# Expert feed-forward phase: token-row gathers run one slot further ahead, with the prologue, semaphore counts and loop tail adjusted to match

A Trainium2 kernel in raw Bass, reviewed for correctness before it was run.

## The reference

~~~python
import numpy as np
import jax
import jax.numpy as jnp
def _softmax(x, axis=-1):
    return jax.nn.softmax(x, axis=axis)
def _gelu(x):
    return jax.nn.gelu(x, approximate=True)
def _silu(x):
    return jax.nn.silu(x)
def _sigmoid(x):
    return jax.nn.sigmoid(x)
def _layernorm(x, axis=-1, eps=1e-05):
    m = jnp.mean(x, axis=axis, keepdims=True)
    v = jnp.var(x, axis=axis, keepdims=True)
    return (x - m) / jnp.sqrt(v + eps)
def _scatter_add(tgt, idx, src, axis=0):
    return tgt.at[idx].add(src)
def _segment_sum(src, seg, n):
    return jax.ops.segment_sum(src, seg, n)
kernel_name = 'mk_adj_ffn_d2_adj_r2_b4b8c9'
def setup_inputs(seed: int=0):
    np.random.seed(seed)
    _w = jnp.asarray
    def _rec_inputs():
        import jax
        import jax.numpy as jnp
        _gk = jax.random.key(seed)
        x = -0.0002928 + 1 * jax.random.normal(jax.random.fold_in(_gk, 1), (4096, 256), jnp.float32)
        _w = (1.0 + jnp.arange(4096, dtype=jnp.float32)) ** (-0.5)
        _w = _w / _w.mean()
        _pij = jnp.clip(0.00195312 * _w[:, None] * _w[None, :], 0.0, 1.0)
        _a = jax.random.uniform(jax.random.fold_in(_gk, 2), (4096, 4096)) < _pij
        _a = jnp.logical_or(_a, jnp.eye(4096, dtype=bool))
        _af = _a.astype(jnp.float32)
        adj = _af
        return (x, adj)
    x, adj = _rec_inputs()
    def _L0_gnn_setup():
        import jax, jax.numpy as jnp
        import numpy as np
        N = 4096
        F_IN = 256
        F_OUT = 256
        DENSITY = 0.01
        key = jax.random.key(seed)
        k_x, k_adj, k_w, k_b = jax.random.split(key, 4)
        input_features = jax.random.normal(k_x, (N, F_IN), dtype=jnp.float32)
        adj = (jax.random.uniform(k_adj, (N, N)) < DENSITY).astype(jnp.float32)
        idx = jnp.arange(N)
        adj = adj.at[idx, idx].set(1.0)
        W = jax.random.normal(k_w, (F_IN, F_OUT), dtype=jnp.float32) / np.sqrt(F_IN)
        b = jax.random.normal(k_b, (F_OUT,), dtype=jnp.float32) * 0.01
        return {'input_features': input_features, 'adj': adj, 'W': W, 'b': b}
    _L0_gnn_all = _L0_gnn_setup()
    _L0_gnn_in = {k: v for k, v in _L0_gnn_all.items() if k in ('W', 'b')}
    del _L0_gnn_all
    def _L0_ffn_setup():
        import jax, jax.numpy as jnp
        import numpy as np
        D_MODEL, D_FF, N_EXPERTS, TOP_K = (256, 1024, 8, 2)
        key = jax.random.key(seed)
        ks = jax.random.split(key, 7)
        B, S = (2, 1024)
        x = jax.random.normal(ks[0], (B, S, D_MODEL), dtype=jnp.float32)
        s1 = 1.0 / np.sqrt(D_MODEL)
        s2 = 1.0 / np.sqrt(D_FF)
        Wg = jax.random.normal(ks[1], (D_MODEL, N_EXPERTS), dtype=jnp.float32) * s1
        bg = jnp.zeros((N_EXPERTS,), dtype=jnp.float32)
        W1 = jax.random.normal(ks[2], (N_EXPERTS, D_MODEL, D_FF), dtype=jnp.float32) * s1
        b1 = jax.random.normal(ks[3], (N_EXPERTS, D_FF), dtype=jnp.float32) * s1
        W2 = jax.random.normal(ks[4], (N_EXPERTS, D_FF, D_MODEL), dtype=jnp.float32) * s2
        b2 = jax.random.normal(ks[5], (N_EXPERTS, D_MODEL), dtype=jnp.float32) * s2
        return {'x': x, 'Wg': Wg, 'bg': bg, 'W1': W1, 'b1': b1, 'W2': W2, 'b2': b2}
    _L0_ffn_all = _L0_ffn_setup()
    _L0_ffn_in = {k: v for k, v in _L0_ffn_all.items() if k in ('Wg', 'bg', 'W1', 'b1', 'W2', 'b2')}
    del _L0_ffn_all
    def _L1_gnn_setup():
        import jax, jax.numpy as jnp
        import numpy as np
        AVG_DEG = 32
        key = jax.random.key(seed)
        k1, k2, k3 = jax.random.split(key, 3)
        N, D_IN, D_OUT = (4096, 256, 256)
        x = jax.random.normal(k1, (N, D_IN), dtype=jnp.float32)
        u = jax.random.uniform(k2, (N, N), dtype=jnp.float32)
        A = (u < AVG_DEG / (2.0 * N)).astype(jnp.float32)
        A = A + A.T
        A = jnp.clip(A, 0.0, 1.0) * (1.0 - jnp.eye(N, dtype=jnp.float32))
        W = jax.random.normal(k3, (D_OUT, D_IN), dtype=jnp.float32) * (1.0 / np.sqrt(D_IN))
        b = jnp.zeros((D_OUT,), dtype=jnp.float32)
        return {'x': x, 'A': A, 'W': W, 'b': b}
    _L1_gnn_all = _L1_gnn_setup()
    _L1_gnn_in = {k: v for k, v in _L1_gnn_all.items() if k in ('W', 'b')}
    del _L1_gnn_all
    def _L1_ffn_setup():
        import jax, jax.numpy as jnp
        import numpy as np
        MARK_AX = 0
        OPCODE_BASE = 16
        OP_SHL = OPCODE_BASE + 23
        OP_SHR = OPCODE_BASE + 24
        ALU_LO = 64
        ALU_HI = 80
        AX_CARRY_LO = 96
        OUTPUT_LO = 128
        OUTPUT_HI = 144
        B, SEQ, D = (8, 16384, 256)
        key = jax.random.key(seed)
        ks = jax.random.split(key, 6)
        x = jax.random.uniform(ks[0], (B, SEQ, D), dtype=jnp.float32) * 0.4
        mark = (jax.random.uniform(ks[1], (B, SEQ)) < 0.75).astype(jnp.float32)
        op_sel = jax.random.randint(ks[2], (B, SEQ), 0, 3)
        lo = jax.random.randint(ks[3], (B, SEQ), 0, 16)
        hi = jax.random.randint(ks[4], (B, SEQ), 0, 16)
        sa = jax.random.randint(ks[5], (B, SEQ), 0, 16)
        oh = lambda idx: jax.nn.one_hot(idx, 16, dtype=jnp.float32)
        x = x.at[..., MARK_AX].set(mark)
        x = x.at[..., OP_SHL].set((op_sel == 1).astype(jnp.float32))
        x = x.at[..., OP_SHR].set((op_sel == 2).astype(jnp.float32))
        x = x.at[..., ALU_LO:ALU_LO + 16].set(oh(lo))
        x = x.at[..., ALU_HI:ALU_HI + 16].set(oh(hi))
        x = x.at[..., AX_CARRY_LO:AX_CARRY_LO + 16].set(oh(sa))
        return {'x_bd': x}
    _L1_ffn_all = _L1_ffn_setup()
    _L1_ffn_in = {k: v for k, v in _L1_ffn_all.items() if k in ()}
    del _L1_ffn_all
    return {'x': x, 'adj': adj, 'L0_gnn_W': _L0_gnn_in['W'], 'L0_gnn_b': _L0_gnn_in['b'], 'L0_ffn_Wg': _L0_ffn_in['Wg'], 'L0_ffn_bg': _L0_ffn_in['bg'], 'L0_ffn_W1': _L0_ffn_in['W1'], 'L0_ffn_b1': _L0_ffn_in['b1'], 'L0_ffn_W2': _L0_ffn_in['W2'], 'L0_ffn_b2': _L0_ffn_in['b2'], 'L1_gnn_W': _L1_gnn_in['W'], 'L1_gnn_b': _L1_gnn_in['b']}
def reference(x, adj, L0_gnn_W, L0_gnn_b, L0_ffn_Wg, L0_ffn_bg, L0_ffn_W1, L0_ffn_b1, L0_ffn_W2, L0_ffn_b2, L1_gnn_W, L1_gnn_b):
    import jax
    import jax.numpy as jnp
    def _L0_gnn_ref(input_features, adj, W, b):
        import jax, jax.numpy as jnp
        import numpy as np
        N = 4096
        F_IN = 256
        F_OUT = 256
        DENSITY = 0.01
        A = (adj != 0).astype(input_features.dtype)
        hidden = input_features @ W + b
        deg = jnp.sum(A, axis=0)
        return A @ hidden / deg[:, None]
    def _L0_ffn_ref(x, Wg, bg, W1, b1, W2, b2):
        import jax, jax.numpy as jnp
        import numpy as np
        D_MODEL, D_FF, N_EXPERTS, TOP_K = (256, 1024, 8, 2)
        B, S, D = x.shape
        xt = x.reshape(B * S, D)
        gate_logits = xt @ Wg + bg
        gate_scores = jax.nn.softmax(gate_logits, axis=-1)
        topk_scores, topk_idx = jax.lax.top_k(gate_scores, TOP_K)
        topk_scores = topk_scores / jnp.sum(topk_scores, axis=-1, keepdims=True)
        combine = jnp.sum(jax.nn.one_hot(topk_idx, N_EXPERTS, dtype=xt.dtype) * topk_scores[..., None], axis=1)
        h = jax.nn.gelu(jnp.einsum('td,edf->etf', xt, W1) + b1[:, None, :], approximate=False)
        expert_out = jnp.einsum('etf,efd->etd', h, W2) + b2[:, None, :]
        out = jnp.einsum('te,etd->td', combine, expert_out)
        return out.reshape(B, S, D)
    def _L1_gnn_ref(x, A, W, b):
        import jax, jax.numpy as jnp
        import numpy as np
        AVG_DEG = 32
        N = A.shape[0]
        A_t = A + jnp.eye(N, dtype=A.dtype)
        deg = jnp.sum(A_t, axis=1)
        d_inv_sqrt = jnp.where(deg > 0, jax.lax.rsqrt(deg), 0.0)
        adj_norm = A_t * d_inv_sqrt[:, None] * d_inv_sqrt[None, :]
        h = adj_norm @ x
        out = h @ W.T + b
        return jax.nn.relu(out)
    def _L1_ffn_ref(x_bd):
        import jax, jax.numpy as jnp
        import numpy as np
        MARK_AX = 0
        OPCODE_BASE = 16
        OP_SHL = OPCODE_BASE + 23
        OP_SHR = OPCODE_BASE + 24
        ALU_LO = 64
        ALU_HI = 80
        AX_CARRY_LO = 96
        OUTPUT_LO = 128
        OUTPUT_HI = 144
        B, SEQ, D = (8, 16384, 256)
        hot = x_bd > 0.5
        first16 = lambda off: jnp.argmax(hot[..., off:off + 16], axis=-1).astype(jnp.int32)
        lo = first16(ALU_LO)
        hi = first16(ALU_HI)
        sa = first16(AX_CARRY_LO)
        val = lo + 16 * hi
        shl = jnp.left_shift(val, sa) & 255
        shr = jnp.right_shift(val, sa)
        mark = hot[..., MARK_AX]
        is_shl = hot[..., OP_SHL]
        is_shr = jnp.logical_and(hot[..., OP_SHR], jnp.logical_not(is_shl))
        act_shl = jnp.logical_and(mark, is_shl)
        act_shr = jnp.logical_and(mark, is_shr)
        active = jnp.logical_or(act_shl, act_shr)
        res = jnp.where(act_shl, shl, jnp.where(act_shr, shr, 0))
        res = jnp.clip(res, 0, 255)
        rlo = res & 15
        rhi = res >> 4
        amp = 2.0 * active.astype(x_bd.dtype)
        add_lo = amp[..., None] * jax.nn.one_hot(rlo, 16, dtype=x_bd.dtype)
        add_hi = amp[..., None] * jax.nn.one_hot(rhi, 16, dtype=x_bd.dtype)
        out = x_bd.at[..., OUTPUT_LO:OUTPUT_LO + 16].add(add_lo)
        out = out.at[..., OUTPUT_HI:OUTPUT_HI + 16].add(add_hi)
        return out
    x = x + _L0_gnn_ref(_layernorm(x, axis=-1), adj, L0_gnn_W, L0_gnn_b)
    x = x + _L0_ffn_ref(_layernorm(x, axis=-1)[None], L0_ffn_Wg, L0_ffn_bg, L0_ffn_W1, L0_ffn_b1, L0_ffn_W2, L0_ffn_b2)[0]
    x = x + _L1_gnn_ref(_layernorm(x, axis=-1), adj, L1_gnn_W, L1_gnn_b)
    x = x + _L1_ffn_ref(_layernorm(x, axis=-1)[None])[0]
    return x
_drawn_inputs = setup_inputs
def setup_inputs(seed=0):
    import zlib
    import numpy as np
    out = dict(_drawn_inputs(seed))
    spreads = {'L0_ffn_bg': (0.0, 0.1), 'L1_gnn_b': (0.0, 0.1)}
    factors = {}
    for name, (base, spread) in spreads.items():
        noise = np.random.default_rng([zlib.crc32(name.encode()), seed]).standard_normal(out[name].shape)
        drawn = base * np.exp(spread * noise) if base else spread * noise
        out[name] = jnp.asarray(drawn.astype(out[name].dtype))
    for name, factor in factors.items():
        out[name] = (out[name] * factor).astype(out[name].dtype)
    return out
~~~

## The kernel before

This version passed the check below.

Parts that the change does not touch are left out, as marked.

~~~python
import concourse.bass as bass
from concourse import mybir
P = 128
T = 4096
NT = T // P
D = 256
DC = D // P
F = 1024
FC = F // P
E = 8
G = 8
NG = NT // G
SWEEP = 1024
NS = T // SWEEP
OT = SWEEP // P
RING = 8
NJG = NT // RING
RING2 = 16
EARLY = 4
HALF_SWEEP = 512
IB = SWEEP // HALF_SWEEP
SLOT = 256
SR = SLOT // P
MAX_SLOTS = (2 * T + E * (SLOT - 1)) // SLOT
MAX_PAIRS = (MAX_SLOTS + 1) // 2
BLOCKS = 2 * MAX_PAIRS * SR
WS = 64.0
YS = 256.0
EPS = 1e-5
# ... lines 30 to 33 left out
ALU = mybir.AluOpType
ACT = mybir.ActivationFunctionType
AX = mybir.AxisListType.X
ds = bass.ds
UNITS = 2 * E * DC
W2_UNIT0 = E * DC
LATE_UNIT0 = 28
LATE_ROWS_UNIT = 24
MIDDLE_RING = 4
LAST_SLOT = 2 * MAX_PAIRS
ROW = D + E
HOTS = 4
XN_RING = 8
FLAG = 1.875
SUM_SCALE = 0.25
# ... lines 49 to 61 left out
def program(nc, x, adjT, W0, b0, Wg, bg, W1, b1t, W2, b2, WL, bL, identity, upper, out):
    ln_rows = nc.dram_tensor("ln_rows", [T + P, ROW], F32, kind="Internal").ap()
    x_rows = nc.dram_tensor("x_rows", [T + P, D], F32, kind="Internal").ap()
    end = nc.sbuf_usable_end - 32
    bottom = -(-nc.sbuf_base // 64) * 64
    X_AT = (end - NT * D * 4) // 64 * 64
    W_AT = X_AT + NT * D * 4 - UNITS * 2 * 1024 * 2
    size = {F32: 4, F16: 2, I32: 4, I16: 2}
    class Region:
        def __init__(self, at, top):
            self.at, self.top = at, top
        def __call__(self, name, shape, dt):
# ... lines 74 to 77 left out
            self.at += -(-n // 64) * 64
            assert self.at <= self.top, (name, self.at, self.top)
            return t
    keep = Region(bottom, W_AT)
# ... lines 82 to 115 left out
    dinv = keep("dinv", [P, NT], F32)
    tokens = keep("tokens", [P, BLOCKS + 4 * SR], I32)
    gates = keep("gates", [P, BLOCKS], F32)
    shift1 = gates[:, 0:NT]
# ... lines 120 to 131 left out
    WORK_AT = keep.at
# ... lines 133 to 137 left out
    AFTER_AGG = work.at
    HALF_UNIT = 512
# ... lines 140 to 144 left out
    LATE_AT = W_AT - 16384
    adj_early = [Region(LATE_AT + k * 4096, W_AT)(f"adj_early{k}", [P, SWEEP], F32) for k in range(EARLY)]
    W2_u = W2.rearrange("e (h f p) d -> (e h) p f d", p=P, f=FC // 2)
    pb = [nc.alloc_psum_tensor(f"bank{i}", [P, 512], F32) for i in range(8)]
    sems = {}
    def sem(name):
        if name not in sems:
            sems[name] = nc.alloc_semaphore(name)
# ... lines 153 to 178 left out
    SUM_AT = w.at
# ... lines 180 to 182 left out
    SUMS_END = w.at
# ... lines 184 to 186 left out
    SHARED_AT = w.at
# ... lines 188 to 204 left out
    blk_hot = [w(f"blk_hot{i}", [P, HOTS, BLOCKS], F16) for i in range(2)]
    chosen16 = [w(f"chosen16{k}", [P, NT, E], F16) for k in range(2)]
    mix = w("mix", [P, NT, E], F32)
    running = w("running", [P, NT + 1, E], F32)
    best = [w(f"best{k}", [P, NT], F32) for k in range(2)]
    nearest = w("nearest", [P, NT], F32)
    end_at = w("end_at", [P, E], F32)
    base = w("base", [P, E], F32)
    lack = running[:, :, :].rearrange("p n e -> p (n e)")[:, 0:BLOCKS]
    one = w("one", [P, NT], F32)
    gap = w("gap", [P, NT], F32)
    gap_exp = w("gap_exp", [P, NT], F32)
    blk = w("blk", [P, 2, NT], F32)
    row = w("row", [P, 2, NT], F32)
    logit, key, score = (pb[i][:, 0:NT * E].rearrange("p (n e) -> p n e", e=E) for i in (3, 4, 5))
    count_ps = pb[6][:, 0:P]
    past = pb[6][:, P:P + 2 * MAX_PAIRS * E].rearrange("p (s e) -> p s e", e=E)
    lack_ps = pb[5][:, 0:BLOCKS]
    same_blk = [pb[k][:, 0:HOTS * BLOCKS].rearrange("p (q b) -> p q b", b=BLOCKS) for k in (4, 3)]
    inside = pb[0][:, 0:NT * E].rearrange("p (n e) -> p n e", e=E)
    total = pb[1][:, 0:NT * E].rearrange("p (n e) -> p n e", e=E)
    small = iter(range(0, 512, NT))
    gap_top = pb[7][:, (at := next(small)):at + NT]
    share = [pb[7][:, (at := next(small)):at + NT] for k in range(3)]
    place_f = [pb[7][:, (at := next(small)):at + NT] for k in range(2)]
    place_i = [pb[7][:, (at := next(small)):at + NT].bitcast(I32) for k in range(2)]
    blk_i = [pb[7][:, (at := next(small)):at + NT].bitcast(I32) for k in range(2)]
    need_i = pb[7][:, (at := next(small)):at + E].bitcast(I32)
    need = pb[7][:, (at := next(small)):at + E]
    slots_f = pb[7][:, (at := next(small)):at + 2 * MAX_PAIRS]
    w1_v = w1_flat.rearrange("p (h a t) f -> p a t h f", h=2, t=2)
    weights = [(ident[:, :], identity),
               (w_f[:, 0, :, :], W0.rearrange("(c p) n -> p c n", p=P)),
               (w_f[:, 1, :, :], WL.rearrange("(c p) n -> p c n", p=P)),
               (w0_end[:, :], W0[D - 1:D, :].partition_broadcast(P)),
               (wg_sb[:, :, :], Wg.rearrange("(c p) n -> p c n", p=P)),
               (wg_end[:, :], Wg[D - 1:D, :].partition_broadcast(P))]
    consts = [(before[:, :], upper),
              (bL_all[:, :], bL.rearrange("(a n) -> a n", a=1).partition_broadcast(P)),
              (bg_all[:, :], bg.rearrange("(a n) -> a n", a=1).partition_broadcast(P)),
              (b1_sb[:, :], b1t)]
    x_v = x.rearrange("(n p) d -> p n d", p=P)
    adj_v = adjT.rearrange("(j p) i -> j p i", p=P)
    W1_unit = W1.rearrange("e (c p) f -> (e c) p f", p=P)
    mine = lambda s: pb[4 * (s % 2):4 * (s % 2) + 4]
    other = lambda s: pb[4 * ((s + 1) % 2):4 * ((s + 1) % 2) + 4]
    late = other(NS - 1) + mine(NS - 1)
    LAST = D - 1
    BIG = 3.0e38
    UNIT_AT = {}
    for s, at in ((0, range(5, 30, 8)), (1, range(4, 30, 5)), (2, range(4, 30, 5))):
        for j in at:
            UNIT_AT[s, j] = len(UNIT_AT)
    assert len(UNIT_AT) == W2_UNIT0 and NS == 4 and RING == G
    def unit_out(u, h):
        return w1_v[:, u, h, :, :]
    def unit_in(t):
        return unit_f[t][:, :].rearrange("p (h f) -> p h f", h=2)
    def middle_stage(u):
        return stage[(u - W2_UNIT0) % MIDDLE_RING]
    def place(n):
        return rows_early[:, n % 4, :] if n < NT // 2 else rows_late[:, n - NT // 2, :]
    def out_row(n, first_tile, tiles, table):
        return table[n * P:(n + tiles) * P, :].rearrange("(n p) d -> p n d", p=P)
    def over_tiles(ap):
        return ap.unsqueeze(1).broadcast_to([P, NT, E])
    def over_experts(ap):
        return ap.unsqueeze(2).broadcast_to([P, NT, E])
    AHEAD = 3
    w = Region(WORK_AT, LATE_AT)
    rows = w("rows", [P, SR, ROW], F32)
    rows_end = w.at
    warm_row = Region(WORK_AT + 8192, LATE_AT)("warm_row", [P, D], F32)
    first_tokens = keep("first_tokens", [P, AHEAD * SR], I32)
    def gather(pool, indices, at):
        for r in range(SR):
            pool.indirect_dma_start(rows[:, r, :], None, ln_rows[:, :],
                                    bass.IndirectOffsetOnAxis(ap=indices[:, at + r:at + r + 1], axis=0)
                                    ).then_inc(sem("rows_loaded"), 16)
    XT_FROM, XT_EACH, ROWS_OUT_AT, ROWS_OUT_LAST = 20, 3, 4, 20
    PIECES = ((0, 2), (2, 6), (8, 8), (16, 8), (24, 8))
    with nc.Block() as block:
        @block.sync
        def _(sp):
            def load_unit(u):
                sp.wait_ge(sem("unit_lo"), u + 1)
                sp.dma_start(unit_f[u % 2][:, :], W1_unit[u]).then_inc(sem(f"unit_loaded{u % 2}"), 16)
            for s in range(NS):
                for j in range(NT):
                    sp.wait_ge(sem("adj_used"), s * NT + j + 1)
                    sp.wait_ge(sem("deg_ready"), s * NT + j + 1)
                    sp.dma_start(adj_f[j % RING][:, :], adj_v[j, :, s * SWEEP:(s + 1) * SWEEP]).then_inc(sem(f"adj_full{j % RING}"), 16)
                    if (s, j) == (0, 3):
                        for dst, src in weights:
                            sp.dma_start(dst, src).then_inc(sem("weights_loaded"), 16)
                    if (s, j) in UNIT_AT:
                        load_unit(UNIT_AT[s, j])
                if s == 0:
                    for dst, src in consts:
                        sp.dma_start(dst, src).then_inc(sem("consts_loaded"), 16)
            def store_x1(g):
                sp.wait_ge(sem("x1_ready"), (g + 1) * G)
                sp.dma_start(x_rows[g * G * P:(g + 1) * G * P, :].rearrange("(n p) d -> p n d", p=P), agg[:, g * G:(g + 1) * G, :]
                             ).then_inc(sem("x1_stored"), 16)
            def store_rows(g):
                sp.wait_ge(sem("rows_lo_ready"), (g + 1) * G)
                k = g * G - NT // 2
                sp.dma_start(ln_rows[g * G * P:(g + 1) * G * P, 0:D].rearrange("(n p) d -> p n d", p=P), rows_late[:, k:k + G, :].bitcast(F32)
                             ).then_inc(sem("late_stored"), 16)
            def load_middle_unit(u):
                k = u - W2_UNIT0
                if k >= MIDDLE_RING:
                    sp.wait_ge(sem("middle_lo"), k - MIDDLE_RING + 1)
                sp.dma_start(middle_stage(u)[:, :].rearrange("p (f d) -> p f d", d=D), W2_u[k]
                             ).then_inc(sem(f"middle_loaded{k % MIDDLE_RING}"), 16)
            for k in range(4):
                sp.wait_ge(sem("adj_used"), 3 * NT + 29 + k + RING)
                sp.wait_ge(sem("deg_ready"), 3 * NT + 29 + k + RING)
                load_middle_unit(W2_UNIT0 + k)
            for g in range(2):
                store_x1(g)
            for k in range(4, 6):
                load_middle_unit(W2_UNIT0 + k)
            store_x1(2)
            for k in range(6, 8):
                load_middle_unit(W2_UNIT0 + k)
            store_rows(2)
            store_x1(3)
            for k in range(8, 10):
                load_middle_unit(W2_UNIT0 + k)
            store_rows(3)
            for k in range(2):
                sp.wait_ge(sem(f"early_stored{k}"), 16 * (NT // 8))
            for k in range(UNITS - LATE_UNIT0):
                sp.dma_start(late_stage[k][:, :].rearrange("p (f d) -> p f d", d=D), W2_u[LATE_UNIT0 - W2_UNIT0 + k]
                             ).then_inc(sem("late_loaded"), 16)
            for u in range(W2_UNIT0 + 10, LATE_UNIT0):
# ... lines 342 to 349 left out
        def _(pool):
# ... lines 351 to 363 left out
            def split_row(n):
                pool.wait_ge(sem("hid_hi_ready"), n + 1)
                pool.tensor_tensor(feat0[:, n, 1, 0:LAST], xn_ring[:, n % XN_RING, 0:LAST], feat0[:, n, 0, 0:LAST], ALU.subtract
                                   ).then_inc(sem("hid_lo_ready"), 1)
            pool.sem_inc(sem("hid_lo_ready"), 2)
            for n in range(NT):
                split_row(n)
# ... lines 371 to 424 left out
            pool.wait_ge(sem("tokens_ready"), 1)
            pool.tensor_copy(first_tokens[:, :], tokens[:, 0:AHEAD * SR]).then_inc(sem("token_ready"), 1)
            pool.wait_ge(sem("token_ready"), 1)
            gather(pool, first_tokens, 0)
            pool.wait_ge(sem("warmed"), 16)
        @block.vector
        def _(v):
            v.sem_inc(sem("unit_lo"), 2)
            v.sem_inc(sem("agg_taken"), 4)
            st = Steps(v, sem("v_norm0"))
            var, r, t1, t2, root = norm0
# ... lines 436 to 619 left out
            for k in range(G + 1):
                if k % 4 == 0 and k < G:
                    degrees(2 * G + k, 4)
                if k < G:
# ... lines 624 to 693 left out
            BATCHES = 2 * NT // HOTS
# ... lines 695 to 716 left out
            st.did(v.scalar_tensor_tensor(out=tokens[:, 0:BLOCKS], in0=found, scalar=float(T // 2), in1=lack,
                                          op0=ALU.add, op1=ALU.add))
            st.did(v.tensor_scalar(tokens[:, BLOCKS:BLOCKS + 4 * SR], spare[:, 0:1].broadcast_to([P, 4 * SR]), float(T // 2), None, ALU.add))
            st.wait()
            v.sem_inc(sem("tokens_ready"), 1)
            st.link(v.tensor_copy(slots_f, slots_i[:, :]))
            st.link(v.tensor_tensor(past, slots_f.unsqueeze(2).broadcast_to([P, 2 * MAX_PAIRS, E]),
# ... lines 724 to 730 left out
        def _(a):
            for g, (at, tiles) in enumerate(PIECES):
                a.dma_start(agg[:, at:at + tiles, :], x_v[:, at:at + tiles, :]).then_inc(sem(f"x_loaded{g}"), 16)
            a.sem_inc(sem("deg_ready"), RING)
            def row_roots(g):
                at, tiles = PIECES[g]
# ... lines 737 to 841 left out
        def _(pe):
            pe.sem_inc(sem("adj_used"), RING)
            def tile_sums(s, j):
                pe.wait_ge(sem(f"adj_full{j % RING}"), (s * (NT // RING) + j // RING) * 16 + 16)
                if s == 0:
                    pe.wait_ge(sem("hid_lo_ready"), j + 1 + 2)
                for h in range(2):
                    for c in range(DC):
                        for ib in range(IB):
                            last = pe.matmul(mine(s)[ib * DC + c][:, :], feat0[:, j, h, c * P:(c + 1) * P],
                                             adj_0[j % RING][:, ib * HALF_SWEEP:(ib + 1) * HALF_SWEEP],
                                             start=(j == 0 and h == 0), stop=(j == NT - 1 and h == 1))
                last.then_inc(sem("adj_used"), 1)
            def rows_out(n, bank):
# ... lines 856 to 920 left out
                        n = (s - 1) * OT + j - at
                        if j == at:
                            pe.wait_ge(sem("w_lo_ready"), 2)
                            pe.wait_ge(sem("pick_set"), 1)
                            pe.wait_ge(sem("sum_lo_ready"), s * 4)
                        if s < NS - 1:
                            pe.wait_ge(sem("agg_taken"), n + 1)
                        elif n >= 2 * OT + 4:
                            pe.wait_ge(sem("x1_ready"), n - 4 + 1)
                        rows_out(n, other(s)[n % OT % 4])
            pe.wait_ge(sem("x1_ready"), (NS - 1) * OT)
            for k in range(OT):
                pe.wait_ge(sem("sum_lo_ready"), (NS - 1) * 4 + k // 4 * DC + DC)
                rows_out((NS - 1) * OT + k, late[k])
            pe.wait_ge(sem("choice_ready"), 1)
            pe.wait_ge(sem("x1_ready"), NT)
            pe.wait_ge(sem("tail_taken"), OT)
            chosen = [chosen16[k][:, :, :].rearrange("p n e -> p (n e)") for k in range(2)]
            pe.matmul(pb[0][:, 0:NT * E], before16[:, :], chosen[0], start=True, stop=False)
            pe.matmul(pb[1][:, 0:NT * E], ones16[:, :], chosen[0], start=True, stop=False)
            pe.wait_ge(sem("choice_ready"), 2)
            pe.matmul(pb[0][:, 0:NT * E], before16[:, :], chosen[1], start=False, stop=True)
            pe.matmul(pb[1][:, 0:NT * E], ones16[:, :], chosen[1], start=False, stop=True).then_inc(sem("ranks_ready"), 1)
            for q in range(2 * NT):
                if q % HOTS == 0:
                    pe.wait_ge(sem("hot_ready"), q // HOTS * 2 + 2)
                i, m = q // HOTS % 2, q % HOTS
                pe.matmul(pb[2][:, 0:BLOCKS], row_hot[i][:, m, :], blk_hot[i][:, m, :], start=(q == 0), stop=(q == 2 * NT - 1)
                          ).then_inc(sem("inverse_used"), 1)
    w = Region(WORK_AT, LATE_AT)
    w.at = rows_end
    warm = w("warm", [P, G], F32)
    rT = w("rT", [P, 2, DC, SLOT], F16)
    act_f = [w(f"act_f{i}", [P, 2, SLOT], F32) for i in range(4)]
    act_h = w("act_h", [P, 2, FC, SLOT], F16)
    y = w("y", [P, SR, D], F32)
    FQ = FC // 2
    token = w("token", [P, (AHEAD + 1) * SR], I32)
    y_f = w("y_f", [P, SR, D], F32)
    b2_all = w("b2_all", [P, E, D], F32)
    UH = 1024 // D
    with nc.Block() as block:
        @block.sync
        def _(sp):
            sp.dma_start(b2_all[:, :, :].rearrange("p e n -> p (e n)"), b2.rearrange("(a e) n -> a (e n)", a=1).partition_broadcast(P)
                         ).then_inc(sem("b2_loaded"), 16)
            sp.wait_ge(sem("w2_parts"), UNITS - W2_UNIT0)
            for j in range(EARLY):
                sp.dma_start(adj_early[j][:, :], adj_v[j, :, 0:SWEEP]).then_inc(sem(f"adj_g_full{j}"), 16)
        @block.gpsimd
        def _(pool):
            pool.sem_inc(sem("y_free"), 1)
            def add_rows(r):
                pool.indirect_dma_start(x_rows[:, :], bass.IndirectOffsetOnAxis(ap=token[:, r:r + 1], axis=0),
                                        y[:, r, :], None, compute_op=ALU.add).then_inc(sem("landed"), 16)
            def landed_until(s, r):
                pool.wait_ge(sem("landed"), (s * SR + r) * 16 + 16)
                pool.sem_inc(sem("waited"), 1)
            def rows_free(s):
                pool.wait_ge(sem("rT_ps_ready"), s + 1)
                pool.wait_ge(sem("gates_taken"), s + 1)
                pool.sem_inc(sem("waited"), 1)
            def take_tokens(s):
                pool.tensor_copy(token[:, :], tokens[:, ds(s * SR, (AHEAD + 1) * SR)]).then_inc(sem("token_ready"), 1)
                pool.wait_ge(sem("token_ready"), s + 1 + 1)
            def scaled(s):
                pool.wait_ge(sem("y_scaled"), (s + 2) * SR)
                pool.sem_inc(sem("waited"), 1)
            assert SR == 2 and AHEAD == 3
            last = pool.value_load(table[0:1, LAST_SLOT:LAST_SLOT + 1], min_val=2 * T // SLOT - 1, max_val=MAX_SLOTS - 1)
            for s in range(2):
                pool.wait_ge(sem("rows_loaded"), (s + 1) * 16 * SR)
                rows_free(s)
                gather(pool, first_tokens, (s + 1) * SR)
            take_tokens(0)
            with pool.Fori(0, last) as s:
                scaled(s)
                add_rows(0)
                rows_free(s + 2)
                gather(pool, token, AHEAD * SR)
                landed_until(s, 0)
                add_rows(1)
                pool.wait_ge(sem("rows_loaded"), (s + 4) * (16 * SR))
                landed_until(s, 1)
                pool.sem_inc(sem("y_free"), 1)
                take_tokens(s + 1)
            scaled(last)
            for r in range(SR):
                add_rows(r)
                landed_until(last, r)
            pool.sem_inc(sem("slots_done"), 1)
        @block.tensor
        def _(pe):
            last_slot = pe.value_load(table[0:1, LAST_SLOT:LAST_SLOT + 1], min_val=2 * T // SLOT - 1, max_val=MAX_SLOTS - 1)
            def transposes(s):
                pe.wait_ge(sem("rows_loaded"), (s + 1) * (16 * SR))
                dst = pb[0][:, :].bitcast(F16).rearrange("p (h c n) -> p h c n", h=2, c=DC)
                for h in range(2):
                    for c in range(DC):
                        for r in range(SR):
                            last = pe.transpose(dst[:, h, c, r * P:(r + 1) * P],
                                                rows[:, r, 0:D].bitcast(F16)[:, h * D + c * P:h * D + (c + 1) * P], ident16[:, :])
                last.then_inc(sem("rT_ps_ready"), 1)
            def expert_of(s):
                return pe.value_load(table[0:1, ds(s, 1)], min_val=0, max_val=E - 1)
            def first_layer(s, e, q):
                pe.wait_ge(sem("act_f_ready"), s * FQ + q + 1)
                for k in range(2):
                    f = 2 * q + k
                    m = 0
                    for c in range(DC):
                        for wh, xh in ((0, 0), (0, 1), (1, 0)):
                            last = pe.matmul(pb[2 + q][:, k * SLOT:(k + 1) * SLOT],
                                             w1_part(e * DC + (f // FQ * W2_UNIT0 + c), wh)[:, (f % FQ) * P:(f % FQ + 1) * P],
                                             rT[:, xh, c, :], start=(m == 0), stop=(m == 5))
                            m += 1
                last.then_inc(sem("act_ps_ready"), 1)
            def second_layer(s, e, q):
                pe.wait_ge(sem("act_h_ready"), s * FQ + q + 1 + FQ)
                for k in range(2):
                    f = 2 * q + k
                    for ah, wh in ((0, 0), (0, 1), (1, 0)):
                        for r in range(SR):
                            last = pe.matmul(pb[6 + r][:, 0:D], act_h[:, ah, f, r * P:(r + 1) * P],
                                             experts[:, ds(e * DC + (W2_UNIT0 + f // UH), 1), wh,
                                                     (f % UH) * D:(f % UH + 1) * D].rearrange("p a n -> p (a n)"),
                                             start=(f == 0 and (ah, wh) == (0, 0)), stop=(f == FC - 1 and ah == 1))
                last.then_inc(sem("act_h_used"), 1)
            def second_layer_may_begin(s, e):
                pe.wait_ge(sem("y_taken"), s + 1)
                pe.wait_ge(sem("w2_parts"), e * 2 + 2)
            pe.sem_inc(sem("act_h_used"), FQ)
            transposes(0)
            e = expert_of(0)
            pe.wait_ge(sem("rT_ready"), 1)
            for q in range(FQ):
                first_layer(0, e, q)
            transposes(1)
            with pe.Fori(0, last_slot) as s:
                e = expert_of(s + 1)
                e2 = expert_of(s)
                pe.wait_ge(sem("rT_ready"), s + 2)
                for q in range(FQ):
                    first_layer(s + 1, e, q)
                transposes(s + 2)
                second_layer_may_begin(s, e2)
                for q in range(FQ):
                    second_layer(s, e2, q)
            e2 = expert_of(last_slot)
            second_layer_may_begin(last_slot, e2)
            for q in range(FQ):
                second_layer(last_slot, e2, q)
        @block.scalar
        def _(a):
            a.sem_inc(sem("act_f_ready"), FQ)
            a.wait_ge(sem("cnt_ready"), 1)
            a.activation(root[:, :], root_in[:, :], ACT.Sqrt).then_inc(sem("cnt_root"), 1)
            a.activation(warm[:, :], std[:, :], ACT.Gelu)
            last_slot = a.value_load(table[0:1, LAST_SLOT:LAST_SLOT + 1], min_val=2 * T // SLOT - 1, max_val=MAX_SLOTS - 1)
            with a.Fori(0, last_slot + 1) as s:
                e = a.value_load(table[0:1, ds(s, 1)], min_val=0, max_val=E - 1)
                for q in range(FQ):
                    a.wait_ge(sem("act_ps_ready"), s * FQ + q + 1)
                    a.wait_ge(sem("act_h_ready"), s * FQ + q + 1)
                    for k in range(2):
                        last = a.activation(act_f[q][:, k, :], pb[2 + q][:, k * SLOT:(k + 1) * SLOT], ACT.Gelu,
                                            bias=b1_sb[:, ds(e * FC + (2 * q + k), 1)], scale=1.0 / WS)
                    last.then_inc(sem("act_f_ready"), 1)
            a.activation(root_warm[:, :], std[:, 0:1], ACT.Sqrt)
        @block.vector
        def _(v):
            v.sem_inc(sem("act_h_ready"), FQ)
            v.sem_inc(sem("y_taken"), 1)
            v.sem_inc(sem("y_scaled"), SR)
            def split_hidden(s, q):
                v.wait_ge(sem("act_f_ready"), s * FQ + q + 1 + FQ)
                v.wait_ge(sem("act_h_used"), s * FQ + q + 1)
                hi = act_h[:, 0, 2 * q:2 * q + 2, :]
                v.tensor_copy(hi, act_f[q][:, :, :]).then_inc(sem("act_hi_ready"), 1)
                v.wait_ge(sem("act_hi_ready"), s * FQ + q + 1)
                v.tensor_tensor(act_h[:, 1, 2 * q:2 * q + 2, :], act_f[q][:, :, :], hi, ALU.subtract
                                ).then_inc(sem("act_h_ready"), 1)
            def next_rows(s):
                e = v.value_load(table[0:1, ds(s, 1)], min_val=0, max_val=E - 1)
                v.wait_ge(sem("rT_ps_ready"), s + 1)
                v.tensor_copy(rT[:, :, :, :].rearrange("p h c n -> p (h c n)"), pb[0][:, :].bitcast(F16)).then_inc(sem("rT_ready"), 1)
                v.tensor_copy(gates[:, ds(s * SR, SR)], rows[:, :, ds(D + e, 1)].rearrange("p r a -> p (r a)")
                              ).then_inc(sem("gates_taken"), 1)
            def split_late(k):
                v.wait_ge(sem("late_hi"), k + 1)
                v.scalar_tensor_tensor(out=experts[:, LATE_UNIT0 + k, 1, :], in0=late_stage[k][:, :], scalar=WS,
                                       in1=experts[:, LATE_UNIT0 + k, 0, :], op0=ALU.mult, op1=ALU.subtract
                                       ).then_inc(sem("w2_parts"), 1)
            def take_y(s):
                e = v.value_load(table[0:1, ds(s, 1)], min_val=0, max_val=E - 1)
                v.wait_ge(sem("act_h_used"), (s + 2) * FQ)
                v.wait_ge(sem("y_scaled"), s * SR + SR)
                for r in range(SR):
                    last = v.scalar_tensor_tensor(out=y_f[:, r, :], in0=pb[6 + r][:, 0:D], scalar=1.0 / WS,
                                                  in1=b2_all[:, ds(e, 1), :].rearrange("p a d -> p (a d)"),
                                                  op0=ALU.mult, op1=ALU.add)
                last.then_inc(sem("y_taken"), 1)
            def scale_y(s):
                v.wait_ge(sem("y_taken"), s + 2)
                v.wait_ge(sem("gates_taken"), s + 1)
                v.wait_ge(sem("y_free"), s + 1)
                for r in range(SR):
                    v.tensor_scalar(y[:, r, :], y_f[:, r, :], gates[:, ds(s * SR + r, 1)], None, ALU.mult
                                    ).then_inc(sem("y_scaled"), 1)
            st = Steps(v, sem("v_root"))
            def count_inputs():
                st.link(v.tensor_scalar(cnt[:, :], tail[:, :, 0], 1.0 / (FLAG * SUM_SCALE), 1.0, ALU.mult, ALU.add))
                v.tensor_scalar(root_in[:, :], cnt[:, :], 1e-30, None, ALU.max).then_inc(sem("cnt_ready"), 1)
            def count_roots():
                v.wait_ge(sem("cnt_root"), 1)
                st.link(v.reciprocal(dinv[:, :], root[:, :]))
                st.link(v.tensor_tensor(square[:, :], dinv[:, :], dinv[:, :], ALU.mult))
                st.link(v.tensor_tensor(root[:, :], square[:, :], root_in[:, :], ALU.mult))
                st.link(v.tensor_scalar(square[:, :], root[:, :], -0.5, 1.5, ALU.mult, ALU.add))
                st.link(v.tensor_tensor(root[:, :], square[:, :], dinv[:, :], ALU.mult))
                st.link(v.scalar_tensor_tensor(out=dinv[:, :], in0=cnt[:, :], scalar=0.0, in1=root[:, :],
                                               op0=ALU.is_gt, op1=ALU.mult))
                st.did(v.tensor_scalar(dinv_y[:, :], dinv[:, :], 1.0 / (YS * FLAG * SUM2_SCALE * WS), None, ALU.mult))
                st.did(v.tensor_scalar(grow[:, :], ident[:, :], 254.0, 1.0, ALU.mult, ALU.add))
                st.link(v.tensor_copy(step16[:, :], step16_i[:, :]))
                for k in range(3):
                    st.did(v.tensor_scalar(rank[:, k * 16:(k + 1) * 16], step16[:, :], -1.0, 16.0, ALU.mult, ALU.add))
            v.sem_inc(sem("w2_parts"), LATE_UNIT0 - W2_UNIT0)
            last_slot = v.value_load(table[0:1, LAST_SLOT:LAST_SLOT + 1], min_val=2 * T // SLOT - 1, max_val=MAX_SLOTS - 1)
            count_inputs()
            next_rows(0)
            count_roots()
            for k in range(2):
                split_late(k)
            for q in range(FQ - 1):
                split_hidden(0, q)
            next_rows(1)
            split_hidden(0, FQ - 1)
            for k in range(2, UNITS - LATE_UNIT0):
                split_late(k)
            v.wait_ge(sem("b2_loaded"), 16)
            with v.Fori(0, last_slot) as s:
                next_rows(s + 2)
                for q in range(FQ):
                    split_hidden(s + 1, q)
                take_y(s)
                scale_y(s)
            take_y(last_slot)
            scale_y(last_slot)
    w = Region(WORK_AT, LATE_AT)
    feat = w("feat", [P, NT, 2, D], F16)
    agg_hi = w("agg_hi", [P, DC, SWEEP], F16)
    agg_lo = w("agg_lo", [P, DC, SWEEP], F16)
    w = Region(W_AT, X_AT)
    adj_g = adj_early + [w(f"adj_g{b}", [P, SWEEP], F32) for b in range(EARLY, RING2)]
    adj_1 = [flags_of(adj_g[b][:, :]) for b in range(RING2)]
    scale = w("scale", [P, G], F32)
    scaled = w("scaled", [P, 2, D], F32)
    proj = w("proj", [P, 2, D], F32)
    made = [w(f"made{i}", [P, G, D], F32) for i in range(2)]
    factor = w("factor", [P, G], F32)
    shift = w("shift", [P, G], F32)
    LOOKED = 112
    z = w("z", [P, G, LOOKED], F32)
    hot = w("hot", [P, G, 3 * 16], F32)
    top = w("top", [P, G, 3], F32)
    idx = w("idx", [P, G, 3], F32)
    idx_i = w("idx_i", [P, G, 3], I32)
    val = w("val", [P, G], F32)
    val_i = w("val_i", [P, G], I32)
    sh_i = w("sh_i", [P, 2, G], I32)
    sh_f = w("sh_f", [P, 2, G], F32)
    flag = w("flag", [P, G, 3], F32)
    act2 = w("act2", [P, 2, G], F32)
    res = w("res", [P, G], F32)
    res_i = w("res_i", [P, G], I32)
    nib_i = w("nib_i", [P, G, 2], I32)
    nib = w("nib", [P, G, 2], F32)
    add32 = w("add32", [P, G, 2, 16], F32)
    out_v = out.rearrange("(n p) d -> p n d", p=P)
    x2_v = x_rows[0:T, :].rearrange("(n p) d -> p n d", p=P)
    MARK, OP_SHL, OP_SHR, ALU_LO, OUTPUT_LO = 0, 39, 40, 64, 128
    assert ALU_LO + 48 == LOOKED
    GROUPS = ((0, 8), (8, 8), (16, 8), (24, 4), (28, 4))
    LAST_GROUP = len(GROUPS) - 1
    assert sum(tiles for _, tiles in GROUPS) == NT
    ROWS_FROM = 3
    last_banks = [pb[k] for k in (2, 3, 6, 7)]
    def halves(s):
        return GROUPS[s][1] * P // HALF_SWEEP
    def sums_before(s):
        return sum(halves(i) * DC for i in range(s))
    def slot_of(s, j):
        return (s * NT + j) % RING2
    def loads_of(s, j):
        return ((s * NT + j) // RING2 + 1) * 16
    def own(s, j):
        return GROUPS[s][0] <= j < GROUPS[s][0] + GROUPS[s][1]
    def bank_of(s, k):
        return last_banks[k] if s == LAST_GROUP else other(s + 1)[k % 4]
    with nc.Block() as block:
        @block.sync
        def _(sp):
            def load_x2(g):
                at, tiles = PIECES[g]
                sp.dma_start(x_sb[:, at:at + tiles, :], x2_v[:, at:at + tiles, :]).then_inc(sem(f"x_loaded{g}"), 16)
            def load_tile(s, j):
                at, tiles = GROUPS[s]
                sp.wait_ge(sem("adj_g_used"), s * NT + j + 1)
                sp.dma_start(adj_g[slot_of(s, j)][:, 0:tiles * P], adj_v[j, :, at * P:(at + tiles) * P]
                             ).then_inc(sem(f"adj_g_full{slot_of(s, j)}"), 16)
            load_x2(0)
            for g in range(1, len(PIECES)):
                load_x2(g)
                if g < 4:
                    for j in range(g * 4, g * 4 + 4):
# ... lines 1237 to 1245 left out
        def _(pool):
# ... lines 1247 to 1253 left out
            def store(s):
                at, tiles = GROUPS[s]
                pool.wait_ge(sem("out_ready"), s + 1)
                pool.dma_start(out_v[:, at:at + tiles, :], made[s % 2][:, 0:tiles, :]).then_inc(sem(f"out_stored{s % 2}"), 16)
            pool.sem_inc(sem("feat_ready"), 2)
            for n in range(NT):
                if own(0, n):
# ... lines 1261 to 1272 left out
        def _(v):
            v.sem_inc(sem("proj_ready"), 4)
            v.sem_inc(sem("x3_ready"), 2)
            def factors(st, tiles, tag, turn):
                part = slice(0, tiles)
# ... lines 1278 to 1408 left out
        def _(pe):
            pe.sem_inc(sem("adj_g_used"), RING2)
            def tile_sums(s, j):
                b = slot_of(s, j)
# ... lines 1413 to 1417 left out
                for h in range(2):
                    for c in range(DC):
                        for ib in range(halves(s)):
                            last = pe.matmul(mine(s)[ib * DC + c][:, :], feat[:, j, h, c * P:(c + 1) * P],
                                             adj_1[b][:, ib * HALF_SWEEP:(ib + 1) * HALF_SWEEP],
                                             start=(j == 0 and h == 0), stop=(j == NT - 1 and h == 1))
                last.then_inc(sem("adj_g_used"), 1)
            def rows_out(s, k):
                project(pe, bank_of(s, k)[:, 0:D], agg_hi, agg_lo, slice(k * P, (k + 1) * P), wLs, D).then_inc(sem("proj_ps_ready"), 1)
            for s in range(len(GROUPS)):
                if s >= 2:
                    pe.wait_ge(sem("proj_ready"), GROUPS[s - 1][0] + 4)
                for j in range(NT):
                    tile_sums(s, j)
                    k = j - ROWS_FROM
                    if s and 0 <= k < GROUPS[s - 1][1]:
                        if k == 0:
                            pe.wait_ge(sem("agg_lo_ready"), sums_before(s))
# ... lines 1436 to 1442 left out
def kernel(x, adj, L0_gnn_W, L0_gnn_b, L0_ffn_Wg, L0_ffn_bg, L0_ffn_W1, L0_ffn_b1, L0_ffn_W2, L0_ffn_b2, L1_gnn_W, L1_gnn_b):
# ... lines 1444 to 1460 left out
    args = [nc.dram_tensor(k, a.shape, mybir.dt.from_np(a.dtype), kind="ExternalInput").ap() for k, a in arrays.items()]
    out = nc.dram_tensor("out", (T, D), F32, kind="ExternalOutput").ap()
# ... lines 1463 to 1466 left out
~~~

## The change

The expert loop gathers normalised token rows for a later slot into the single `rows` buffer while earlier slots are computed. The change raises `AHEAD` from 3 to 4, so that the gather in GpSimd trip `s` fetches slot `s + 4` and rows are ready before TensorE reaches their transposes. The prologue issues one more gather. TensorE and VectorE each add one credit after their loops to stand in for a slot that is fetched but never consumed.

~~~diff
--- before.py
+++ after.py
@@ -269,9 +269,9 @@
     def over_tiles(ap):
         return ap.unsqueeze(1).broadcast_to([P, NT, E])
     def over_experts(ap):
         return ap.unsqueeze(2).broadcast_to([P, NT, E])
-    AHEAD = 3
+    AHEAD = 4
     w = Region(WORK_AT, LATE_AT)
     rows = w("rows", [P, SR, ROW], F32)
     rows_end = w.at
     warm_row = Region(WORK_AT + 8192, LATE_AT)("warm_row", [P, D], F32)
@@ -985,23 +985,23 @@
                 pool.wait_ge(sem("token_ready"), s + 1 + 1)
             def scaled(s):
                 pool.wait_ge(sem("y_scaled"), (s + 2) * SR)
                 pool.sem_inc(sem("waited"), 1)
-            assert SR == 2 and AHEAD == 3
+            assert SR == 2 and AHEAD == 4
             last = pool.value_load(table[0:1, LAST_SLOT:LAST_SLOT + 1], min_val=2 * T // SLOT - 1, max_val=MAX_SLOTS - 1)
-            for s in range(2):
+            for s in range(AHEAD - 1):
                 pool.wait_ge(sem("rows_loaded"), (s + 1) * 16 * SR)
                 rows_free(s)
                 gather(pool, first_tokens, (s + 1) * SR)
             take_tokens(0)
             with pool.Fori(0, last) as s:
                 scaled(s)
                 add_rows(0)
-                rows_free(s + 2)
+                rows_free(s + 3)
                 gather(pool, token, AHEAD * SR)
                 landed_until(s, 0)
                 add_rows(1)
-                pool.wait_ge(sem("rows_loaded"), (s + 4) * (16 * SR))
+                pool.wait_ge(sem("rows_loaded"), (s + 5) * (16 * SR))
                 landed_until(s, 1)
                 pool.sem_inc(sem("y_free"), 1)
                 take_tokens(s + 1)
             scaled(last)
@@ -1065,8 +1065,11 @@
                 transposes(s + 2)
                 second_layer_may_begin(s, e2)
                 for q in range(FQ):
                     second_layer(s, e2, q)
+            pe.wait_ge(sem("rT_ready"), last_slot + 2)
+            pe.wait_ge(sem("rows_loaded"), (last_slot + 3) * (16 * SR))
+            pe.sem_inc(sem("rT_ps_ready"), 1)
             e2 = expert_of(last_slot)
             second_layer_may_begin(last_slot, e2)
             for q in range(FQ):
                 second_layer(last_slot, e2, q)
@@ -1164,8 +1167,10 @@
                 for q in range(FQ):
                     split_hidden(s + 1, q)
                 take_y(s)
                 scale_y(s)
+            v.wait_ge(sem("rT_ps_ready"), last_slot + 3)
+            v.sem_inc(sem("gates_taken"), 1)
             take_y(last_slot)
             scale_y(last_slot)
     w = Region(WORK_AT, LATE_AT)
     feat = w("feat", [P, NT, 2, D], F16)
~~~

## The check

The check is the build for the chip, then a run in the instruction-level simulator with its race detector on. The run must end, and the outputs must be finite and agree with the reference within bounds. The ways it can end:

A. it passes
B. a data race: two accesses to the same memory (SBUF, PSUM or DRAM) that nothing orders, a PSUM bank conflict among them
C. a semaphore race: a wait that different increments can meet, or an increment or clear that is not ordered with a wait and can change what the wait sees
D. deadlock or hang: instructions wait on each other for ever, whether the build finds the cycle, the simulator stops, or the run times out
E. NaN or inf turns up in an output or on the way
F. wrong values: finite, but they differ from the reference by more than the check allows
G. a read of memory that was never written or still holds another tile's data, or an access out of bounds
H. the build refuses the kernel: no space, an operand or instruction that the hardware rules do not allow, or a check of the builder such as low-precision accumulation
I. the chip stops the program with an error

## The review, before the run

**Loop-tail semaphore counts (riskiest).** Write L for `last`.
- GpSimd's final trip, s = L-1, runs `rows_free(s + 3)`. It needs `rT_ps_ready` ≥ L+3 and `gates_taken` ≥ L+3.
- TensorE transposes slots 0..L+1, giving L+2 increments, and `pe.sem_inc(sem("rT_ps_ready"), 1)` makes L+3.
- VectorE's `next_rows` covers the same slots, giving L+2, and `v.sem_inc(sem("gates_taken"), 1)` makes L+3.
- Gathers number 1 + 3 + L = L+4. The last wait, `(s + 5) * (16 * SR)`, asks for (L+4)·32.

All of these match exactly.

**Deadlock at the tail.**
- TensorE waits for `rT_ready` ≥ L+2, supplied by `next_rows(L+1)` in VectorE trip L-1.
- It then waits for `rows_loaded` ≥ (L+3)·32. That is the gather of slot L+2, issued in GpSimd trip L-2 after `rows_free(L+1)`, which real transposes and gate copies satisfy.
- VectorE leaves its loop after `scale_y(L-1)`, which needs `y_free` ≥ L: the initial 1 plus GpSimd trips 0..L-2.
- The credits then release GpSimd trip L-1, whose `y_free` releases `scale_y(L)`.

There is no cycle.

**Deadlock in prologue and steady state.**
- The new prologue gather, slot 3, needs `transposes(2)` and `next_rows(2)` from trip 0 of the other engines. Neither waits on GpSimd beyond slot 2's load, and `scale_y(0)` uses the initial `y_free`.
- GpSimd trip s needs `transposes(s+3)` and `next_rows(s+3)`, both in trip s+1. On VectorE that comes before `scale_y(s+1)`, the point that needs GpSimd trip s finished. TensorE's `second_layer(s)` needs only counts that VectorE raised earlier: `y_taken`, `act_h_ready` and `w2_parts`.

**Semaphore races from the extra increments.**
- The TensorE credit cannot stand in for `transposes(L+1)`, because `rT_ready` ≥ L+2 proves that slot was consumed.
- The `rows_loaded` wait proves that GpSimd has passed `rows_free(L+1)`. The VectorE credit follows `rT_ps_ready` ≥ L+3, so neither credit can satisfy an earlier wait.
- TensorE's `rows_loaded` wait cannot be met by slot L+3's gather, which comes after the credits.

**Reuse of `rows`.**
- Each gather of slot k follows `rows_free(k-1)`, so both readers of slot k-1 are finished.
- Trip 0 does not itself wait for slot 3's load, but `rT_ps_ready` ≥ 4 follows TensorE's `rows_loaded` ≥ 128.
- Slot L+2 is never read. Its overwrite by slot L+3 is ordered by the `rows_loaded` wait in trip L-2.
- Two DMAs share `rows_loaded`, but every wait asks for the full 32 per slot. That fits the Trainium skill, "DMA: Bandwidth & Descriptors", where only the full increment means the data landed.

**Token indices and bounds.**
- `first_tokens` has 8 columns, and prologue reads end at columns 6 and 7.
- `MAX_SLOTS` = 39, `MAX_PAIRS` = 20 and `BLOCKS` = 80, so `tokens` is 88 wide. `take_tokens(38)` reads 76..85. Even a conservative bound of 39 gives 78..87, which fits.
- The furthest slot gathered is 41, columns 82..83. Those are filled by the `tokens[:, BLOCKS:BLOCKS + 4 * SR]` write before `tokens_ready`.
- `take_tokens(s + 1)` overwrites `token` only after the gather and both adds have completed.

**Space.** `first_tokens` grows from 24 to 32 bytes and `token` from 32 to 40. `Region` rounds each to 64, so no address moves.

**`y`, accumulation, PSUM.** The `landed_until` calls still separate all adds, and `y_free` still follows both. `transposes(s+2)` into `pb[0]` still follows `rT_ready` ≥ s+2.

**Numerics.** The arithmetic is unchanged. The extra gathered slot feeds no computation.

**End of block.** The last gather has landed before GpSimd leaves, so `feat` can reuse the space.

The place that deserves the least trust is the pair of artificial credits after the TensorE and VectorE loops. Their counts and order close with the lines above.

A 91%, B 2%, C 2%, D 2%, E 0.5%, F 1%, G 0.5%, H 0.7%, I 0.3%

Forecast: A

## The result

The version passed the check.

## An earlier try

An earlier version of this change failed with a semaphore race:

~~~text
SemaphoreRace: DVE (I-5911) waits for semaphore $200 rT_ps_ready >= 38, which can be met by PE (I-5324) (incremented it to 38) and also by PE (I-5493) (incremented it to 39): on hardware the wait may pass after either.
~~~

From that version to this one:

~~~diff
--- before.py
+++ after.py
@@ -1060,18 +1060,20 @@
                 e = expert_of(s + 1)
                 e2 = expert_of(s)
                 pe.wait_ge(sem("rT_ready"), s + 2)
                 for q in range(FQ):
                     first_layer(s + 1, e, q)
                 transposes(s + 2)
                 second_layer_may_begin(s, e2)
                 for q in range(FQ):
                     second_layer(s, e2, q)
+            pe.wait_ge(sem("rT_ready"), last_slot + 2)
+            pe.wait_ge(sem("rows_loaded"), (last_slot + 3) * (16 * SR))
             pe.sem_inc(sem("rT_ps_ready"), 1)
             e2 = expert_of(last_slot)
             second_layer_may_begin(last_slot, e2)
             for q in range(FQ):
                 second_layer(last_slot, e2, q)
         @block.scalar
         def _(a):
             a.sem_inc(sem("act_f_ready"), FQ)
             a.wait_ge(sem("cnt_ready"), 1)
@@ -1160,18 +1162,19 @@
             for k in range(2, UNITS - LATE_UNIT0):
                 split_late(k)
             v.wait_ge(sem("b2_loaded"), 16)
             with v.Fori(0, last_slot) as s:
                 next_rows(s + 2)
                 for q in range(FQ):
                     split_hidden(s + 1, q)
                 take_y(s)
                 scale_y(s)
+            v.wait_ge(sem("rT_ps_ready"), last_slot + 3)
             v.sem_inc(sem("gates_taken"), 1)
             take_y(last_slot)
             scale_y(last_slot)
     w = Region(WORK_AT, LATE_AT)
     feat = w("feat", [P, NT, 2, D], F16)
     agg_hi = w("agg_hi", [P, DC, SWEEP], F16)
     agg_lo = w("agg_lo", [P, DC, SWEEP], F16)
     w = Region(W_AT, X_AT)
     adj_g = adj_early + [w(f"adj_g{b}", [P, SWEEP], F32) for b in range(EARLY, RING2)]
~~~

## Which parts matter

Each of these was run through the same check:

- the change without its part at lines 1003 to 1003 (from `pool.wait_ge(sem("rows_loaded"), (s + 4) * (16 * SR))`) of the kernel before: passed the check
- the change without its part at lines 1069 to 1069 (from `e2 = expert_of(last_slot)`) of the kernel before: deadlocked ("DeadlockException: Deadlock detected! / simulate(): machine quiescent with 5 timeline(s) still parked — deadlock: /   core 0 I-4617: parked on SemWait { wait: SyncWait { sync_type: semaphore, id: 200, ant_name: Some("rT_ps_ready"), wait_mode: sem_ge_reg, wait_value: None, wait_reg: Some("Pool_tmp_4613") }, receive_overhead_ns: 8 }")
- the change without its part at lines 1168 to 1168 (from `take_y(last_slot)`) of the kernel before: deadlocked ("DeadlockException: Deadlock detected! / simulate(): machine quiescent with 5 timeline(s) still parked — deadlock: /   core 0 I-4617: parked on SemWait { wait: SyncWait { sync_type: semaphore, id: 201, ant_name: Some("gates_taken"), wait_mode: sem_ge_reg, wait_value: None, wait_reg: Some("Pool_tmp_4613") }, receive_overhead_ns: 8 }")

## Why

**The number of trips.** Write L for `last`/`last_slot`. Without credits, `rT_ps_ready` gets L+2 increments: `transposes` runs for slots 0 to L+1. The earlier try's message says that one PE instruction incremented it to 38 and another to 39. That fits L+2 = 38 and the PE credit as 39, so L = 36 for these inputs.

**The credits are needed.** In GpSimd's last trip, s = 35, `rows_free(s + 3)` asks for 39 on both `rT_ps_ready` and `gates_taken`. The real work supplies 38 of each.
- Without the three TensorE lines, GpSimd parks on `rT_ps_ready` and the run deadlocks. VectorE's wait for `last_slot + 3`, after its loop, can never be met either.
- Without the two VectorE lines, GpSimd parks on `gates_taken`. In code order, VectorE's remaining `scale_y(36)` needs `y_free` ≥ 37, which GpSimd raises only after that parked wait.

Both runs are shown. What VectorE does in each is inferred from the code.

**The credits must not meet older waits.** The earlier try had the right totals and still failed. VectorE's wait for `rT_ps_ready` ≥ 38 is `next_rows(37)`, in its trip 35. In TensorE's trip 35, `second_layer(35)` follows `transposes(37)`. It needs `split_hidden(35)` from VectorE trip 34, but nothing from VectorE trip 35. TensorE could therefore add its credit before VectorE had passed the wait, and either 38 or 39 could release it.

`pe.wait_ge(sem("rT_ready"), last_slot + 2)` closes this. The 38th `rT_ready` increment comes from the copy behind VectorE's wait.

GpSimd also waits for 38, in `rows_free(37)` of trip 34. By count, the `rT_ready` wait does not show that GpSimd has passed this one, though it does show that the 38 real increments came before the credit. Reaching `next_rows(37)` requires `scale_y(34)`, hence `y_free` ≥ 35, which proves only GpSimd trips 0 to 33. `pe.wait_ge(sem("rows_loaded"), (last_slot + 3) * (16 * SR))` shows that GpSimd has passed it: 39·32 = 1248 needs the gather of slot 38, issued in GpSimd trip 34 behind `rows_free(37)`. The final version passes with both waits. Neither was left out alone (not run).

VectorE's new wait before its `gates_taken` credit looks redundant by count. The preceding `scale_y(35)` needs `y_free` ≥ 36, so GpSimd has reached the `y_free` increment of trip 34 and passed its `gates_taken` ≥ 38. Removing only that wait was not run.

**The tail waits introduce no cycle.** The 38th `rT_ready` comes from VectorE trip 35, and the gather of slot 38 from GpSimd trip 34. Neither needs a credit. The gather of slot 39 comes after the credits, so it cannot meet TensorE's 1248.

**The single `rows` buffer.** Each loop gather of slot s+4 follows `rows_free(s + 3)`: both readers of the previous slot are done. In trip 35 the previous slot, 38, has no reader; the credits meet the wait, and TensorE's credit follows that slot's load. TensorE reads a slot only after its full 32 on `rows_loaded`. The last gather takes the total to 40·32 = 1280, which GpSimd's last wait asks for.

**The `(s + 5)` wait.** The check also passes with `(s + 4)`. The order on `rows` inside the loop does not need the longer wait, because `rows_free` in the next trip already depends on `transposes(s + 4)` or, in trip 35, on TensorE's credit, which waits for the load of slot 38. The shorter wait leaves two things without an explicit load wait: `take_tokens(s + 1)` rewriting `token` after the gather, and the final gather at the end of the block. The passing run does not say what made these acceptable.

**Indices.** `tokens` has 88 columns. The last slot gathered here is 39, columns 78 and 79. At the bound of 38 for `last` it is slot 41, columns 82 and 83, which the spare-token write fills.

## On a chip

The pass covers one routing of tokens (L = 36 by count), and no timing is shown, so whether the deeper gather saves time on a chip is open. The waits ask for the full 16 per gather DMA, which the Trainium skill, "DMA: Bandwidth & Descriptors", gives as the only value that means all data has landed. Why the shorter `(s + 4)` wait also passes, and whether it would be safe on a chip, rests on nothing shown.

## The review in hindsight

The review was right, and the deciding step was the section on extra increments: "The TensorE credit cannot stand in for `transposes(L+1)`, because `rT_ready` ≥ L+2 proves that slot was consumed." The earlier try lacked that wait, along with the two other new waits, and raced at that place. The count of L+3 on both semaphores agrees with the two deadlocks when a credit is left out and with the pass when both are there.

It also saw that the `rows_loaded` wait proves that GpSimd has passed `rows_free(L+1)`, a second waiter that the earlier message does not mention.

One right step had a second ground. For the VectorE credit it relied on the new wait for `rT_ps_ready` ≥ L+3. The `y_free` wait in `scale_y(L-1)`, which it had already counted under the deadlock heading, gives the same order. It also closed the end of the block with "The last gather has landed before GpSimd leaves", which holds for this version; the run with the shorter `(s + 4)` wait passes too, so the check did not depend on the longer wait.

## What to carry to other kernels

When a prefetch runs further ahead, count the last trip's waits against the real increments: each missing one needs a stand-in increment or a change to the wait, and here leaving either stand-in out deadlocked. Then list every older wait on the same semaphore, on each engine, and show that the stand-in cannot be what meets it, for example because its waiter has passed before the stand-in fires. Check too that what the released wait guards, here the overwriting of slot 38 in `rows` after its load, is ordered by something else. Right totals are not enough: the earlier try had them and still failed with a semaphore race.
